# A change to a kernel

A Trainium2 kernel in raw Bass for eight cores. Each change is traced through the code before it is run; then its result is given, and at the end why.

## The inputs

The reference program's inputs, by name, type and shape, before any split over the cores:

~~~text
L0_attn_x: float32 [8, 4096, 1024]
L0_attn_Wg: float32 [1536, 1024]
L0_attn_Wi: float32 [1536, 1024]
L0_attn_conv_w: float32 [1536, 1, 4]
L0_attn_conv_b: float32 [1536]
L0_attn_lru_Wi: float32 [1536, 1536]
L0_attn_lru_bi: float32 [1536]
L0_attn_lru_Wg: float32 [1536, 1536]
L0_attn_lru_bg: float32 [1536]
L0_attn_lam: float32 [1536]
L0_attn_Wo: float32 [1024, 1536]
L0_ffn_W_r: float32 [1024, 1024]
L0_ffn_W_k: float32 [1024, 1024]
L0_ffn_W_v: float32 [1024, 1024]
L0_ffn_mu_r: float32 [1024]
L0_ffn_mu_k: float32 [1024]
~~~

## The kernel

This version passes the check below. Lines that stand in the diff are not repeated here, as marked.

~~~python
import numpy as np
import concourse.bass as bass
import concourse.mybir as mybir
from contextlib import ExitStack
from concourse.bass_utils import run_bass_kernel_spmd
F32 = mybir.dt.float32
BF16 = mybir.dt.bfloat16
F16 = mybir.dt.float16
AF = mybir.ActivationFunctionType
ALU = mybir.AluOpType
D, H = 1024, 1536
ND, NH = 8, 12
N_CORES = 8
T, HT, BT = 1024, 512, 128
NB = T // BT
XP = T + 16
UP = T + 4
# ... lines 18 to 67 stand in the diff
WPOS = {(nm, j): i for i, (nm, j, _) in enumerate(WORDER)}
NKEPT = 2 * NH + ND + 2 * NH
KEPT = ("wi", "wg", "wk", "lwi", "lwg")
def build_program(S):
    NCH = S // T
    assert S % T == 0
    nc = bass.Bass("TRN2", target_bir_lowering=False)
    x_d = nc.dram_tensor("x", [D, S], F32, kind="ExternalInput")
    xt_d = nc.dram_tensor("xt", [S, D], F32, kind="ExternalInput")
    out_d = nc.dram_tensor("out", [D, S], F32, kind="ExternalOutput")
    cvec_d = nc.dram_tensor("cvec", [128, 112], F32, kind="ExternalInput")
    w_in = {nm: nc.dram_tensor(nm, [nb * 128, K], F32, kind="ExternalInput")
            for nm, (nb, K) in GEOM.items()}
    w_scr = {nm: nc.dram_tensor(nm + "_s", [GEOM[nm][0] * 128, GEOM[nm][1]], BF16,
                                kind="Internal") for nm in KEPT}
    stack = ExitStack()
    def sb(name, shape, dt):
        return stack.enter_context(nc.sbuf_tensor(name, shape, dt))
    xn = [sb(f"xn{i}", [128, ND * XP], BF16) for i in range(2)]
    xs = sb("xs", [128, ND * T], BF16)
    ka = sb("ka", [128, ND * T], BF16)
    y = sb("y", [128, NH * T], BF16)
    gg = sb("gg", [128, NH * T], BF16)
    u = sb("u", [128, N_U * UP], BF16)
    hist = sb("hist", [128, NH * 4], BF16)
# ... lines 93 to 104 stand in the diff
    s_half, bi_h, bg_h, hc = (sc[:, k * NH:(k + 1) * NH] for k in range(4))
    omu = sc[:, 4 * NH:]
    cb = sb("cb", [128, 2], F32)
    bst = sb("bst", [128, 2 * 12], F32)
    mv = sb("mv", [128, NB * 2], F32)
# ... lines 110 to 117 stand in the diff
    d_f = [sem(f"d_f{b}") for b in range(NB)]
    d_w = [sem(f"d_w{s}") for s in range(RING)]
    d_xt = [sem(f"d_xt{s}") for s in range(N_XT)]
    d_tp = [sem(f"d_tp{s}") for s in range(N_XTN)]
    d_xa = [sem(f"d_xa{s}") for s in range(N_XA)]
    d_o = [sem(f"d_o{s}") for s in range(N_XA)]
    d_s = [sem(f"d_s{s}") for s in range(RING)]
    p = sem("p")
    p_t = sem("p_t")
    g_id = sem("g_id")
    v_ms = sem("v_ms")
    v_bs = sem("v_bs")
    v_mv = sem("v_mv")
    v_rs = sem("v_rs")
    v_ln = sem("v_ln")
    v_ev = sem("v_ev")
    v_cc = sem("v_cc")
    v_y = sem("v_y")
    v_xr = sem("v_xr")
    v_xk = sem("v_xk")
    v_halo = sem("v_halo")
    v_ig = sem("v_ig")
    v_xb = sem("v_xb")
    v_scan = sem("v_scan")
    v_hc = sem("v_hc")
    v_gh = sem("v_gh")
    v_e = sem("v_e")
    v_xe = sem("v_xe")
    v_o = sem("v_o")
    a_c = sem("a_c")
    a_sd = sem("a_sd")
    a_xtn = sem("a_xtn")
    a_ev = sem("a_ev")
    a_hr = sem("a_hr")
    a_u = sem("a_u")
    a_w3 = sem("a_w3")
    a_hs = sem("a_hs")
    a_re = sem("a_re")
    a_ka = sem("a_ka")
    a_gg = sem("a_gg")
    a_sr = sem("a_sr")
    a_sk = sem("a_sk")
    a_ti = sem("a_ti")
    a_tg = sem("a_tg")
    a_al = sem("a_al")
    a_sq = sem("a_sq")
    a_be = sem("a_be")
# ... lines 165 to 175 stand in the diff
        b = (j % N_U) * UP + lo
        return u[:, b:b + n]
    def tokens(c, b):
        if c == 0 and b >= N_XT:
            return xa[:, (b - N_XT) * D:(b - N_XT + 1) * D]
        s = b if c == 0 else (NB * (c - 1) + b) % N_XT
        return xt[:, s * D:(s + 1) * D]
    def normal(b):
        return xtn[:, (b % N_XTN) * D:(b % N_XTN + 1) * D]
    def wslot(c, m):
        return (NW * c + m) % RING
    def wview(c, nm, j):
        s = wslot(c, WPOS[nm, j])
        return ring[:, s * H: s * H + GEOM[nm][1]]
    def landed(n, slots):
        return 16 * (n // slots + 1)
    def tokens_landed(e, c, b):
        if c == 0:
            e.wait_ge(d_f[b], 16)
# ... lines 195 to 213 stand in the diff
    def ln_set(c, b):
        if c == 0:
            return b + 1
# ... lines 217 to 308 stand in the diff
            st = bst[:, 12 * (i % 2):12 * (i % 2) + 12]
            tokens_landed(e, c, b)
            if i >= 2:
                e.wait_ge(v_mv, i - 1)
            for k in range(2):
                e.bn_stats(st[:, 6 * k:6 * k + 6], tokens(c, b)[:, k * 512:(k + 1) * 512]
                           ).then_inc(v_bs, 1)
            if c > 0:
                e.wait_ge(a_sd, ln_set(c - 1, b))
                e.wait_ge(v_ln, ln_set(c - 1, b))
            e.wait_ge(v_bs, 2 * i + 2)
            e.bn_aggr(mv[:, 2 * b:2 * b + 2], st).then_inc(v_mv, 1)
        def scales(c, lo, hi):
            e.wait_ge(v_mv, NB * c + hi)
            e.wait_ge(a_sd, ln_set(c, lo))
            if c > 0:
                e.wait_ge(a_xtn, NB * (c - 1) + hi)
            e.reciprocal(rstd[:, lo:hi], sd[:, lo:hi]).then_inc(v_rs, 1)
            e.wait_ge(v_rs, ln_set(c, lo))
# ... lines 328 to 407 stand in the diff
        e.memset(hist[:], 0.0).then_inc(v_ms, 1)
        e.memset(xn_tiles(0, 0, ND, 15, 1), 0.0).then_inc(v_ms, 1)
        e.wait_ge(v_ms, 5)
        stats(0, 0)
        for b in range(NB):
# ... lines 413 to 429 stand in the diff
                for b in range(3):
                    stats(c + 1, b)
# ... lines 432 to 461 stand in the diff
        def normalize(c, b):
            i = NB * c + b
            e.wait_ge(v_ln, ln_set(c, b))
            if i >= NB + N_XTN:
                n = i - NB - N_XTN
                e.wait_ge(d_tp[n % N_XTN], landed(n, N_XTN))
            elif i >= N_XTN:
                e.wait_ge(p_t, 2 * (i - N_XTN) + 2)
            e.activation(normal(b), tokens(c, b), AF.Identity,
                         bias=nmr[:, b:b + 1], scale=rstd[:, b:b + 1]
                         ).then_inc(a_xtn, 1)
        def deviation(c, lo, hi):
            e.wait_ge(v_mv, NB * c + hi)
            if c > 0:
# ... lines 476 to 593 stand in the diff
        e.activation(s_half, cv[:, 60:72], AF.Exp).then_inc(a_c, 1)
        e.wait_ge(a_c, 1)
        e.activation(s_half, s_half, AF.Ln, bias=1.0).then_inc(a_c, 1)
        e.wait_ge(a_c, 2)
        e.activation(s_half, s_half, AF.Copy, scale=-4.0).then_inc(a_c, 1)
        e.activation(bi_h, cv[:, 72:84], AF.Copy, scale=0.5).then_inc(a_c, 1)
        e.activation(bg_h, cv[:, 84:96], AF.Copy, scale=0.5).then_inc(a_c, 1)
        e.activation(omu, cv[:, 96:112], AF.Copy, scale=-1.0, bias=1.0
                     ).then_inc(a_c, 1)
        e.wait_ge(a_c, 6)
        deviation(0, 0, 1)
        for b in range(NB + 1):
            if b + 1 < NB:
# ... lines 607 to 631 stand in the diff
                    deviation(c + 1, 0, 3)
                elif 3 <= j < 6:
                    normalize(c + 1, j - 3)
                elif j == 6:
# ... lines 636 to 662 stand in the diff
        e.memset(ident[:], 1.0).then_inc(g_id, 1)
        e.wait_ge(g_id, 1)
        e.affine_select(ident[:], ident[:], [[-1, 128]], ALU.is_equal, 0.0, base=0,
                        channel_multiplier=1).then_inc(g_id, 1)
        for c in range(NCH):
            for m, (nm, j, _) in enumerate(WORDER):
# ... lines 669 to 678 stand in the diff
                    src = w_in[nm]
                else:
                    src = w_scr[nm]
                    if c == 1:
                        e.wait_ge(d_s[m % RING], landed(m, RING))
                e.dma_start(wview(c, nm, j), src.ap()[j * 128:(j + 1) * 128, :]
                            ).then_inc(d_w[s], 16)
    def sync_program(e):
        def load_tokens(c, b):
            n = NB * (c - 1) + b
            if n >= N_XT:
                e.wait_ge(a_xtn, NB + n - N_XT + 1)
            else:
                e.wait_ge(a_xtn, n + 1)
            t0 = c * T + b * BT
            e.dma_start(tokens(c, b), xt_d.ap()[t0:t0 + BT, :]
                        ).then_inc(d_xt[n % N_XT], 16)
        def transpose_block(c, b):
# ... lines 697 to 716 stand in the diff
                e.wait_ge(d_w[m % RING], landed(m, RING))
                e.dma_start(w_scr[nm].ap()[j * 128:(j + 1) * 128, :],
                            wview(0, nm, j)).then_inc(d_s[m % RING], 16)
        e.dma_start(cv[:], cvec_d.ap()[:, :]).then_inc(d_cv, 16)
        for b in range(NB):
            e.dma_start(tokens(0, b), xt_d.ap()[b * BT:(b + 1) * BT, :]
                        ).then_inc(d_f[b], 16)
        for c in range(NCH):
            last = c + 1 == NCH
            if c == 0:
                store_weights(0, NH)
            if not last:
                for b in range(N_XT):
                    load_tokens(c + 1, b)
            if c == 0:
                store_weights(NH, 2 * NH + ND)
            if not last:
                for b in range(NB // 2):
                    transpose_block(c + 1, b)
                    load_tokens(c + 1, b + N_XT)
                    if c == 0:
                        store_weights(2 * NH + ND + 2 * b, 2 * NH + ND + 2 * b + 2)
            if c == 0:
                store_weights(2 * NH + ND + NB, NKEPT)
                e.wait_ge(a_xtn, NB)
            for i in range(N_XA):
                load_residual(c, i)
            for s, step in enumerate(TAIL):
                if not last and s == 0:
                    transpose_block(c + 1, 4)
                    load_tokens(c + 1, NB - 1)
                elif not last and 2 <= s < 5:
# ... lines 749 to 761 stand in the diff
        blk.vector(vector_program)
        blk.gpsimd(gpsimd_program)
        blk.sync(sync_program)
    return nc
def _blk(W, nb, K):
    a = np.asarray(W, dtype=np.float32).reshape(nb, 128, K // 128, 128)
    a = a.transpose(0, 3, 2, 1)
    return np.ascontiguousarray(a.reshape(nb * 128, K))
def make_inputs(x_b, Wg, Wi, conv_w, conv_b, lru_Wi, lru_bi, lru_Wg, lru_bg,
                lam, Wo, W_r, W_k, W_v, mu_r, mu_k):
    cv = np.zeros((128, 112), np.float32)
    cv[:, 0:48] = np.asarray(conv_w, np.float32).reshape(NH, 128, 4) \
        .transpose(1, 0, 2).reshape(128, 48)
    cv[:, 48:60] = np.asarray(conv_b, np.float32).reshape(NH, 128).T
    cv[:, 60:72] = np.asarray(lam, np.float32).reshape(NH, 128).T
    cv[:, 72:84] = np.asarray(lru_bi, np.float32).reshape(NH, 128).T
    cv[:, 84:96] = np.asarray(lru_bg, np.float32).reshape(NH, 128).T
    cv[:, 96:104] = np.asarray(mu_r, np.float32).reshape(ND, 128).T
    cv[:, 104:112] = np.asarray(mu_k, np.float32).reshape(ND, 128).T
    shared = {
        "cvec": cv,
        "wg": _blk(Wg, NH, D),
        "wi": _blk(Wi, NH, D),
        "lwi": _blk(lru_Wi, NH, H),
        "lwg": _blk(lru_Wg, NH, H),
        "wo": _blk(Wo, ND, H),
        "wr": _blk(W_r, ND, D),
        "wk": _blk(W_k, ND, D),
        "wv": _blk(W_v, ND, D),
    }
    m = dict(shared)
    m["x"] = np.ascontiguousarray(np.asarray(x_b, np.float32).T)
    m["xt"] = np.ascontiguousarray(np.asarray(x_b, np.float32))
    return m
def kernel(L0_attn_x, L0_attn_Wg, L0_attn_Wi, L0_attn_conv_w, L0_attn_conv_b,
           L0_attn_lru_Wi, L0_attn_lru_bi, L0_attn_lru_Wg, L0_attn_lru_bg,
           L0_attn_lam, L0_attn_Wo, L0_ffn_W_r, L0_ffn_W_k, L0_ffn_W_v,
           L0_ffn_mu_r, L0_ffn_mu_k):
    x = np.asarray(L0_attn_x, np.float32)
    B, S, _ = x.shape
    nc = build_program(S)
    in_maps = []
    for b in range(B):
        in_maps.append(make_inputs(
            x[b], L0_attn_Wg, L0_attn_Wi, L0_attn_conv_w, L0_attn_conv_b,
            L0_attn_lru_Wi, L0_attn_lru_bi, L0_attn_lru_Wg, L0_attn_lru_bg,
            L0_attn_lam, L0_attn_Wo, L0_ffn_W_r, L0_ffn_W_k, L0_ffn_W_v,
            L0_ffn_mu_r, L0_ffn_mu_k))
    res = run_bass_kernel_spmd(nc, in_maps, core_ids=list(range(N_CORES)))
    out = np.stack([np.ascontiguousarray(np.asarray(r["out"]).T)
                    for r in res.results], axis=0)
    return out.astype(np.float32)
~~~

## The check

Each version is built for the chip and then run in the instruction-level simulator with its race detector on. The run must end, and the outputs must be finite and agree with the reference within bounds. A version can fail by a data race, a semaphore race, a deadlock, NaN or inf, wrong values, a read of memory that it has not written, or a refusal by the build. The simulator fills memory that was never written with NaN and refuses most reads of bytes that still belong to an earlier tile. The race detector takes semaphore waits and drains, with what follows from them, as order. Queue order serves between TensorE's matmuls and transposes, except in the row-tile case below; on another engine it does not order a compute instruction's write after an earlier compute instruction's read, whatever the distance. It also counts as data races, when nothing orders them, two engines on one PSUM bank and 32-partition quadrant, reads included; two matmuls from different row tiles of one tiling mode into one bank and quadrant; and two Pool instructions in which different Q7 cores both read or both write the same 16 partitions, the cores being counted from each operand's start partition. A wait on an engine's compute instruction covers its earlier compute instructions. Most reads of SBUF or PSUM bytes last written under another tensor's name are refused, padding included.

## Change 1, to the kernel above

~~~diff
--- before.py
+++ after.py
@@ -18,50 +18,52 @@
 RING = 7
 LAG = 3
 AHEAD = 2
-N_U, N_XT, N_XTN, N_XA, N_TMP, N_AL, N_TT, N_TG = 3, 3, 2, 10, 3, 6, 7, 2
-BATCHES = ((0, 4), (4, 8), (8, 12), (12, 16), (16, 20), (20, 22), (22, 24))
+N_U, N_XT, N_XTN, N_XA, N_TMP, N_AL, N_TT, N_TG = 2, 3, 2, 5, 2, 3, 3, 1
+BATCHES = ((0, 2), (2, 4), (4, 6), (6, 8), (8, 10), (10, 11), (11, 12))
 GEOM = {
     "wi": (NH, D), "wr": (ND, D), "wg": (NH, D),
     "lwi": (NH, H), "lwg": (NH, H),
     "wk": (ND, D), "wv": (ND, D), "wo": (ND, H),
 }
-G_K, G_L, G_TAIL = 48, 64, 112
-def g_u(j, h):
-    return 4 * j + 2 * h
-def g_g(j, h):
-    return 4 * j + 2 * h + 1
+P_K, P_L, P_TAIL = 24, 32, 56
 def tail_steps():
-    steps = [[("r", j, h) for j in range(AHEAD) for h in range(2)]]
+    steps = [[("r", j) for j in range(AHEAD)]]
     for s in range(ND + LAG):
         step = []
-        for h in range(2):
-            if s < ND:
-                step.append(("v", s, h))
-            if s + AHEAD < ND:
-                step.append(("r", s + AHEAD, h))
+        if s < ND:
+            step.append(("v", s))
+        if s + AHEAD < ND:
+            step.append(("r", s + AHEAD))
         if s >= LAG:
-            step += [("o", s - LAG, 0), ("o", s - LAG, 1)]
+            step.append(("o", s - LAG))
         steps.append(step)
     return steps
 TAIL = tail_steps()
 LN_SETS = ((0, 3), (3, 4), (4, 7), (7, 8))
-G_T = {}
+P_T = {}
 for _step in TAIL:
     for _t in _step:
-        G_T[_t] = G_TAIL + len(G_T)
-T_G = {n: t for t, n in G_T.items()}
-NG = G_TAIL + len(G_T)
+        P_T[_t] = P_TAIL + len(P_T)
+T_P = {n: t for t, n in P_T.items()}
+NP = P_TAIL + len(P_T)
+NG = 2 * NP
+def first_done(n):
+    if n < P_K:
+        return 4 * (n // 2) + n % 2 + 1
+    return 2 * n + 1
+def pair_done(n):
+    if n < P_K:
+        return 4 * (n // 2) + n % 2 + 3
+    return 2 * n + 2
 def weight_order():
     o = []
     for j in range(NH):
-        o += [("wi", j, g_u(j, 1)), ("wg", j, g_g(j, 1))]
-    o += [("wk", j, G_K + 2 * j + 1) for j in range(ND)]
+        o += [("wi", j, 2 * j), ("wg", j, 2 * j + 1)]
+    o += [("wk", j, P_K + j) for j in range(ND)]
     for j in range(NH):
-        o += [("lwi", j, G_L + 4 * j + 2), ("lwg", j, G_L + 4 * j + 3)]
+        o += [("lwi", j, P_L + 2 * j), ("lwg", j, P_L + 2 * j + 1)]
     for step in TAIL:
-        for kind, j, h in step:
-            if h == 0:
-                o.append(("w" + kind, j, G_T[kind, j, 1]))
+        o += [("w" + kind, j, P_T[kind, j]) for kind, j in step]
     return o
 WORDER = weight_order()
 NW = len(WORDER)
@@ -93,12 +95,12 @@
     ring = sb("ring", [128, RING * H], BF16)
     xt = sb("xt_sb", [128, N_XT * D], F32)
     xtn = sb("xtn", [128, N_XTN * D], BF16)
-    xa = sb("xa", [128, N_XA * HT], F32)
-    tmp = sb("tmp", [128, N_TMP * HT], F32)
-    al = sb("al", [128, N_AL * HT], F32)
-    sh = sb("sh", [128, 2 * HT], F32)
-    tt = sb("tt", [128, N_TT * HT], F16)
-    tg = sb("tg", [128, N_TG * HT], F16)
+    xa = sb("xa", [128, N_XA * T], F32)
+    tmp = sb("tmp", [128, N_TMP * T], F32)
+    al = sb("al", [128, N_AL * T], F32)
+    sh = sb("sh", [128, T], F32)
+    tt = sb("tt", [128, N_TT * T], F16)
+    tg = sb("tg", [128, N_TG * T], F16)
     cv = sb("cv", [128, 112], F32)
     ident = sb("ident", [128, 128], BF16)
     sc = sb("sc", [128, 4 * NH + 2 * ND], F32)
@@ -110,8 +112,8 @@
     sd = sb("sd", [128, NB], F32)
     rstd = sb("rstd", [128, NB], F32)
     nmr = sb("nmr", [128, NB], F32)
-    psum = [stack.enter_context(nc.psum_tensor(f"pb{i}", [128, HT], F32))
-            for i in range(8)]
+    psum = [stack.enter_context(nc.psum_tensor(f"pb{i}", [128, T], F32))
+            for i in range(4)]
     def sem(name):
         return stack.enter_context(nc.semaphore("sem_" + name))
     d_cv = sem("d_cv")
@@ -165,11 +167,13 @@
     a_tr = sem("a_tr")
     def half(buf, j, h):
         return buf[:, j * T + h * HT: j * T + (h + 1) * HT]
+    def tile(buf, j):
+        return buf[:, j * T:(j + 1) * T]
     def slot(buf, i, n):
-        return buf[:, (i % n) * HT:(i % n + 1) * HT]
-    def xnv(c, j, h, back=0):
-        b = j * XP + 16 + h * HT - back
-        return xn[c % 2][:, b:b + HT]
+        return buf[:, (i % n) * T:(i % n + 1) * T]
+    def xnv(c, j, lo, n):
+        b = j * XP + 16 + lo
+        return xn[c % 2][:, b:b + n]
     def xn_tiles(c, lo, hi, col, n):
         return xn[c % 2].rearrange("p (j n) -> p j n", j=ND)[:, lo:hi, col:col + n]
     def uv(j, lo, n):
@@ -195,19 +199,18 @@
         else:
             n = NB * (c - 1) + b
             e.wait_ge(d_xt[n % N_XT], landed(n, N_XT))
-    def on_vector(b, k):
-        return k == 1 and b % 2 == 1
+    def on_vector(b):
+        return b in (2, 5)
     EV = {}
     for b in range(NB):
-        for k in range(2):
-            EV[b, k] = 1 + len([t for t in EV if on_vector(*t) == on_vector(b, k)])
-    def first_evicted(e, b, k):
-        e.wait_ge(v_ev if on_vector(b, k) else a_ev, EV[b, k])
-    def evict_first(e, b, k):
-        e.wait_ge(p_t, 2 * b + k + 1)
-        src = psum[2 * (b % 4) + k][:, :].rearrange("p (j n) -> p j n", j=4)
-        dst = xn_tiles(0, 4 * k, 4 * k + 4, 16 + b * BT, BT)
-        if on_vector(b, k):
+        EV[b] = 1 + len([t for t in EV if on_vector(t) == on_vector(b)])
+    def first_evicted(e, b):
+        e.wait_ge(v_ev if on_vector(b) else a_ev, EV[b])
+    def evict_first(e, b):
+        e.wait_ge(p_t, b + 1)
+        src = psum[2 + b % 2].rearrange("p (j n) -> p j n", j=ND)
+        dst = xn_tiles(0, 0, ND, 16 + b * BT, BT)
+        if on_vector(b):
             e.tensor_copy(dst, src).then_inc(v_ev, 1)
         else:
             e.activation(dst, src, AF.Copy).then_inc(a_ev, 1)
@@ -217,92 +220,95 @@
         return NB + 4 * (c - 1) + [lo <= b < hi for lo, hi in LN_SETS].index(True) + 1
     def xn_landed(e, c, h):
         if c == 0:
-            for b, k in ((4 * h + 3, 0), (4 * h + 3, 1)):
-                first_evicted(e, b, k)
+            for b in ((2, 3), (5, 7))[h]:
+                first_evicted(e, b)
             return
         for b in (4 * h + 2, 4 * h + 3):
             n = NB * (c - 1) + b
             e.wait_ge(d_tp[n % N_XTN], landed(n, N_XTN))
     def tensor_program(e):
-        def bank_free(c, n):
-            n -= 8
+        def banks_free(c, n):
+            n -= 4
             if n < 0:
-                c, n = c - 1, n + NG
+                c, n = c - 1, n + NP
             if c < 0:
                 return
-            if n < G_K:
-                e.wait_ge(a_gg if n % 2 else a_w3, 24 * c + n // 2 + 1)
-            elif n < G_L:
-                e.wait_ge(a_re, 16 * c + n - G_K + 1)
-            elif n < G_TAIL:
-                e.wait_ge(a_tg if n % 2 else a_ti, 24 * c + (n - G_L) // 2 + 1)
+            if n < P_K:
+                e.wait_ge(a_gg if n % 2 else a_w3, 12 * c + n // 2 + 1)
+            elif n < P_L:
+                e.wait_ge(a_re, 8 * c + n - P_K + 1)
+            elif n < P_TAIL:
+                e.wait_ge(a_tg if n % 2 else a_ti, 12 * c + (n - P_L) // 2 + 1)
             else:
-                kind, j, h = T_G[n]
-                if kind == "r":
-                    e.wait_ge(a_tr, 16 * c + 2 * j + h + 1)
-                elif kind == "v":
-                    e.wait_ge(v_e, 16 * c + 2 * j + h + 1)
-                else:
-                    e.wait_ge(v_o, 16 * c + 2 * j + h + 1)
+                kind, j = T_P[n]
+                e.wait_ge({"r": a_tr, "v": v_e, "o": v_o}[kind], 8 * c + j + 1)
         def group(c, n, nm, j, h, moving, ready):
-            m = WPOS[nm, j]
             if h == 0:
+                m = WPOS[nm, j]
                 e.wait_ge(d_w[wslot(c, m)], landed(NW * c + m, RING))
-            bank_free(c, n)
+                banks_free(c, n)
             w = wview(c, nm, j)
             nk = GEOM[nm][1] // 128
             for k in range(nk):
-                if j == 0 and ready is not None:
+                if j == 0 and h == 0 and ready is not None:
                     ready(k)
-                mm = e.matmul(psum[n % 8][:, :], w[:, k * 128:(k + 1) * 128],
-                              moving(k), start=(k == 0), stop=(k == nk - 1))
+                mm = e.matmul(psum[n % 4][:, h * HT:(h + 1) * HT],
+                              w[:, k * 128:(k + 1) * 128], moving(k, h),
+                              start=(k == 0), stop=(k == nk - 1))
             mm.then_inc(p, 1)
-        e.wait_ge(g_id, 2)
-        for b in range(NB):
+        def transpose_first(b):
             e.wait_ge(a_xtn, b + 1)
+            if b >= 2:
+                first_evicted(e, b - 2)
             for j in range(ND):
-                if b >= 4 and j % 4 == 0:
-                    first_evicted(e, b - 4, j // 4)
-                q = j % 4
-                mm = e.matmul(psum[2 * (b % 4) + j // 4][:, q * 128:(q + 1) * 128],
+                mm = e.matmul(psum[2 + b % 2][:, j * BT:(j + 1) * BT],
                               normal(b)[:, j * 128:(j + 1) * 128], ident[:, :],
                               start=True, stop=True)
-                if q == 3:
-                    mm.then_inc(p_t, 1)
+            mm.then_inc(p_t, 1)
+        e.wait_ge(g_id, 2)
+        for b in range(4):
+            transpose_first(b)
         for c in range(NCH):
             for j in range(NH):
                 for h in range(2):
                     if j == 0:
-                        if c == 0 and h == 0:
-                            first_evicted(e, 5, 0)
-                            first_evicted(e, 5, 1)
                         xn_landed(e, c, h)
-                    group(c, g_u(j, h), "wi", j, h, lambda k: xnv(c, k, h), None)
-                    group(c, g_g(j, h), "wg", j, h, lambda k: xnv(c, k, h), None)
+                    group(c, 2 * j, "wi", j, h,
+                          lambda k, h: xnv(c, k, h * HT, HT), None)
+                    if c == 0 and j == 0 and h == 0:
+                        transpose_first(4)
+                        transpose_first(5)
+                    group(c, 2 * j + 1, "wg", j, h,
+                          lambda k, h: xnv(c, k, h * HT, HT), None)
+                    if c == 0 and j == 0 and h == 0:
+                        transpose_first(6)
+                        transpose_first(7)
+                        first_evicted(e, 5)
+                        first_evicted(e, 7)
             for j in range(ND):
                 for h in range(2):
-                    group(c, G_K + 2 * j + h, "wk", j, h,
-                          lambda k: half(xs, k, h),
-                          lambda k: e.wait_ge(v_xk, 16 * c + 8 * h + k + 1))
+                    group(c, P_K + j, "wk", j, h, lambda k, h: half(xs, k, h),
+                          lambda k: e.wait_ge(v_xk, 8 * c + k + 1))
             for j in range(NH):
                 for h in range(2):
-                    q = 2 * j + h
-                    group(c, G_L + 2 * q, "lwi", j, h, lambda k: half(y, k, h),
-                          lambda k: e.wait_ge(v_y, 24 * c + 2 * k + h + 1))
-                    group(c, G_L + 2 * q + 1, "lwg", j, h,
-                          lambda k: half(y, k, h), None)
+                    group(c, P_L + 2 * j, "lwi", j, h, lambda k, h: half(y, k, h),
+                          lambda k: e.wait_ge(v_y, 12 * c + k + 1))
+                for h in range(2):
+                    group(c, P_L + 2 * j + 1, "lwg", j, h,
+                          lambda k, h: half(y, k, h), None)
             for step in TAIL:
-                for kind, j, h in step:
-                    n = G_T[kind, j, h]
-                    if kind == "r":
-                        group(c, n, "wr", j, h, lambda k: half(xs, k, h),
-                              lambda k: e.wait_ge(v_xr, 16 * c + 8 * h + k + 1))
-                    elif kind == "v":
-                        group(c, n, "wv", j, h, lambda k: half(ka, k, h),
-                              lambda k: e.wait_ge(a_ka, 16 * c + 2 * k + h + 1))
-                    else:
-                        group(c, n, "wo", j, h, lambda k: half(gg, k, h),
-                              lambda k: e.wait_ge(v_gh, 24 * c + 2 * k + h + 1))
+                for kind, j in step:
+                    for h in range(2):
+                        n = P_T[kind, j]
+                        if kind == "r":
+                            group(c, n, "wr", j, h, lambda k, h: half(xs, k, h),
+                                  lambda k: e.wait_ge(v_xr, 8 * c + k + 1))
+                        elif kind == "v":
+                            group(c, n, "wv", j, h, lambda k, h: half(ka, k, h),
+                                  lambda k: e.wait_ge(a_ka, 8 * c + k + 1))
+                        else:
+                            group(c, n, "wo", j, h, lambda k, h: half(gg, k, h),
+                                  lambda k: e.wait_ge(v_gh, 12 * c + k + 1))
     def vector_program(e):
         def stats(c, b):
             i = NB * c + b
@@ -328,80 +334,74 @@
             e.scalar_tensor_tensor(nmr[:, lo:hi], mv[:, 2 * lo:2 * hi:2], -1.0,
                                    rstd[:, lo:hi], ALU.mult, ALU.mult
                                    ).then_inc(v_ln, 1)
-        def shift_k(c, i):
-            j, h = i % 8, i // 8
-            e.wait_ge(a_sk, 16 * c + i + 1)
-            e.scalar_tensor_tensor(half(xs, j, h), xnv(c, j, h),
-                                   cv[:, 104 + j:105 + j], slot(sh, i, 2),
-                                   ALU.mult, ALU.add).then_inc(v_xk, 1)
-        def shift_r(c, i):
-            j, h = i % 8, i // 8
-            e.wait_ge(a_sr, 16 * c + i + 1)
-            e.scalar_tensor_tensor(half(xs, j, h), xnv(c, j, h),
-                                   cv[:, 96 + j:97 + j], slot(sh, i, 2),
-                                   ALU.mult, ALU.add).then_inc(v_xr, 1)
-        def conv(c, j, h):
-            i = 24 * c + 2 * j + h
-            t = slot(tmp, 2 * j + h, N_TMP)
+        def shift_k(c, j):
+            e.wait_ge(a_sk, 8 * c + j + 1)
+            e.scalar_tensor_tensor(tile(xs, j), xnv(c, j, 0, T), cv[:, 104 + j:105 + j],
+                                   sh[:, :], ALU.mult, ALU.add).then_inc(v_xk, 1)
+        def shift_r(c, j):
+            e.wait_ge(a_sr, 8 * c + j + 1)
+            e.scalar_tensor_tensor(tile(xs, j), xnv(c, j, 0, T), cv[:, 96 + j:97 + j],
+                                   sh[:, :], ALU.mult, ALU.add).then_inc(v_xr, 1)
+        def conv(c, j):
+            i = 12 * c + j
+            t = slot(tmp, j, N_TMP)
             e.wait_ge(a_w3, i + 1)
             for tap in (2, 1):
                 if tap == 1:
                     e.wait_ge(v_cc, 2 * i + 1)
-                e.scalar_tensor_tensor(t, uv(j, h * HT + tap, HT),
+                e.scalar_tensor_tensor(t, uv(j, tap, T),
                                        cv[:, 4 * j + tap:4 * j + tap + 1], t,
                                        ALU.mult, ALU.add).then_inc(v_cc, 1)
             e.wait_ge(v_cc, 2 * i + 2)
-            e.scalar_tensor_tensor(half(y, j, h), uv(j, h * HT, HT),
-                                   cv[:, 4 * j:4 * j + 1], t,
+            e.scalar_tensor_tensor(tile(y, j), uv(j, 0, T), cv[:, 4 * j:4 * j + 1], t,
                                    ALU.mult, ALU.add).then_inc(v_y, 1)
-        def recur(c, q):
-            j, h = q // 2, q % 2
-            i = 24 * c + q
-            b = slot(tmp, q, N_TMP)
+        def recur(c, j):
+            i = 12 * c + j
+            b = slot(tmp, j, N_TMP)
             e.wait_ge(a_be, i + 1)
-            e.scalar_tensor_tensor(b, slot(tt, 40 * c + q, N_TT), 1.0, b,
+            e.scalar_tensor_tensor(b, slot(tt, 20 * c + j, N_TT), 1.0, b,
                                    ALU.add, ALU.mult).then_inc(v_ig, 1)
             e.wait_ge(v_ig, i + 1)
-            e.tensor_mul(b, b, half(y, j, h)).then_inc(v_xb, 1)
+            e.tensor_mul(b, b, tile(y, j)).then_inc(v_xb, 1)
             e.wait_ge(v_xb, i + 1)
-            if h == 0:
-                first = hc[:, j:j + 1]
-                if c > 0:
-                    e.wait_ge(v_hc, 12 * (c - 1) + j + 1)
-            else:
-                o = ((q - 1) % N_TMP) * HT + HT - 1
-                first = tmp[:, o:o + 1]
-                e.wait_ge(v_scan, i)
-            e.tensor_tensor_scan(b, slot(al, q, N_AL), b, first, ALU.mult, ALU.add
-                                 ).then_inc(v_scan, 1)
+            if c > 0:
+                e.wait_ge(v_hc, 12 * (c - 1) + j + 1)
+            e.tensor_tensor_scan(b, slot(al, j, N_AL), b, hc[:, j:j + 1],
+                                 ALU.mult, ALU.add).then_inc(v_scan, 1)
             e.wait_ge(v_scan, i + 1)
-            if h == 1:
-                e.tensor_copy(hc[:, j:j + 1], b[:, HT - 1:HT]).then_inc(v_hc, 1)
+            e.tensor_copy(hc[:, j:j + 1], b[:, T - 1:T]).then_inc(v_hc, 1)
             e.wait_ge(a_gg, i + 1)
-            e.tensor_mul(half(gg, j, h), half(gg, j, h), b).then_inc(v_gh, 1)
-        def gated(c, j, h):
-            i = 2 * j + h
-            r = 16 * c + i
-            t = slot(tmp, i, N_TMP)
-            if i >= N_TMP:
+            e.tensor_mul(tile(gg, j), tile(gg, j), b).then_inc(v_gh, 1)
+        def gated(c, j):
+            r = 8 * c + j
+            n = P_T["v", j]
+            t = slot(tmp, j, N_TMP)
+            if j >= N_TMP:
                 e.wait_ge(v_xe, r - N_TMP + 1)
             else:
-                e.wait_ge(v_gh, 24 * c + 24)
+                e.wait_ge(v_gh, 12 * c + 12)
             e.wait_ge(a_tr, r + 1)
-            e.wait_ge(p, NG * c + G_T["v", j, h] + 1)
-            e.scalar_tensor_tensor(t, slot(tt, 40 * c + 24 + i, N_TT), 1.0,
-                                   psum[G_T["v", j, h] % 8][:, :], ALU.add, ALU.mult
+            e.wait_ge(p, NG * c + pair_done(n))
+            e.scalar_tensor_tensor(t, slot(tt, 20 * c + 12 + j, N_TT), 1.0,
+                                   psum[n % 4][:, :], ALU.add, ALU.mult
                                    ).then_inc(v_e, 1)
             e.wait_ge(v_e, r + 1)
             e.wait_ge(d_xa[r % N_XA], landed(r, N_XA))
             a = slot(xa, r, N_XA)
             e.tensor_add(a, a, t).then_inc(v_xe, 1)
-        def output(c, j, h):
-            r = 16 * c + 2 * j + h
+        def output(c, j):
+            r = 8 * c + j
+            n = P_T["o", j]
             a = slot(xa, r, N_XA)
-            e.wait_ge(p, NG * c + G_T["o", j, h] + 1)
             e.wait_ge(v_xe, r + 1)
-            e.tensor_add(a, a, psum[G_T["o", j, h] % 8][:, :]).then_inc(v_o, 1)
+            if r + 1 < 8 * NCH:
+                e.wait_ge(p, NG * c + pair_done(n))
+                e.tensor_add(a, a, psum[n % 4][:, :]).then_inc(v_o, 1)
+                return
+            e.wait_ge(p, NG * c + first_done(n))
+            e.tensor_add(a[:, :HT], a[:, :HT], psum[n % 4][:, :HT]).then_inc(v_o, 1)
+            e.wait_ge(p, NG * c + pair_done(n))
+            e.tensor_add(a[:, HT:], a[:, HT:], psum[n % 4][:, HT:]).then_inc(v_o, 1)
         e.memset(cb[:, 0:1], 0.25 * 1.000001).then_inc(v_ms, 1)
         e.memset(cb[:, 1:2], 1e-5).then_inc(v_ms, 1)
         e.memset(hc, 0.0).then_inc(v_ms, 1)
@@ -413,17 +413,14 @@
             if b + 1 < NB:
                 stats(0, b + 1)
             scales(0, b, b + 1)
-            if b >= 2 and on_vector(b - 1, 1):
-                evict_first(e, b - 1, 1)
-        evict_first(e, NB - 1, 1)
+            if b >= 1 and on_vector(b - 1):
+                evict_first(e, b - 1)
         for c in range(NCH):
             last = c + 1 == NCH
             for j in range(NH):
-                conv(c, j, 0)
-                conv(c, j, 1)
+                conv(c, j)
                 if j < ND:
-                    shift_k(c, 2 * j)
-                    shift_k(c, 2 * j + 1)
+                    shift_k(c, j)
             if not last:
                 e.tensor_copy(xn_tiles(c + 1, 0, ND, 15, 1),
                               xn_tiles(c, 0, ND, 15 + T, 1)).then_inc(v_halo, 1)
@@ -432,30 +429,29 @@
                 scales(c + 1, 0, 3)
                 stats(c + 1, 3)
                 scales(c + 1, 3, 4)
-            for i in range(4):
-                shift_r(c, i)
-            for lo, hi in BATCHES:
-                for q in range(lo, hi):
-                    recur(c, q)
-                    if hi < 20 and q >= lo + 2:
-                        i = hi + 2 * (q - lo - 2)
-                        if i < 16:
-                            shift_r(c, i)
-                            shift_r(c, i + 1)
-                    if last:
-                        continue
-                    if 9 <= q < 12:
-                        stats(c + 1, q - 5)
-                    elif q == 15:
-                        scales(c + 1, 4, 7)
-                    elif q == 21:
-                        stats(c + 1, 7)
+            shift_r(c, 0)
+            shift_r(c, 1)
+            for j in range(NH):
+                recur(c, j)
+                if j + 2 < ND:
+                    shift_r(c, j + 2)
+                if last:
+                    continue
+                if j == 4:
+                    stats(c + 1, 4)
+                elif j == 5:
+                    stats(c + 1, 5)
+                    stats(c + 1, 6)
+                elif j == 7:
+                    scales(c + 1, 4, 7)
+                elif j == 10:
+                    stats(c + 1, 7)
             for s, step in enumerate(TAIL):
-                for kind, j, h in step:
+                for kind, j in step:
                     if kind == "v":
-                        gated(c, j, h)
+                        gated(c, j)
                     elif kind == "o":
-                        output(c, j, h)
+                        output(c, j)
                 if not last and s == 1:
                     scales(c + 1, 7, 8)
     def scalar_program(e):
@@ -476,118 +472,112 @@
                 e.wait_ge(v_rs, ln_set(c - 1, hi - 1))
             e.activation(sd[:, lo:hi], mv[:, 2 * lo + 1:2 * hi:2], AF.Sqrt,
                          bias=cb[:, 1:2]).then_inc(a_sd, 1)
-        def shift_k(c, i):
-            j, h = i % 8, i // 8
-            if i >= 2:
-                e.wait_ge(v_xk, 16 * c + i - 1)
+        def shift_k(c, j):
+            if j >= 1:
+                e.wait_ge(v_xk, 8 * c + j)
             elif c > 0:
-                e.wait_ge(v_xr, 16 * c)
+                e.wait_ge(v_xr, 8 * c)
                 e.wait_ge(v_halo, c)
-            xn_landed(e, c, h)
-            e.activation(slot(sh, i, 2), xnv(c, j, h, 1), AF.Copy,
+            for h in range(2):
+                xn_landed(e, c, h)
+            e.activation(sh[:, :], xnv(c, j, -1, T), AF.Copy,
                          scale=omu[:, ND + j:ND + j + 1]).then_inc(a_sk, 1)
-        def shift_r(c, i):
-            j, h = i % 8, i // 8
-            if i >= 2:
-                e.wait_ge(v_xr, 16 * c + i - 1)
+        def shift_r(c, j):
+            if j >= 1:
+                e.wait_ge(v_xr, 8 * c + j)
             else:
-                e.wait_ge(v_xk, 16 * c + 16)
-            e.activation(slot(sh, i, 2), xnv(c, j, h, 1), AF.Copy,
+                e.wait_ge(v_xk, 8 * c + 8)
+            e.activation(sh[:, :], xnv(c, j, -1, T), AF.Copy,
                          scale=omu[:, j:j + 1]).then_inc(a_sr, 1)
-        def restore(c, j):
+        def evict_u(c, j):
+            i = 12 * c + j
+            n = 2 * j
             if j >= N_U:
-                e.wait_ge(v_y, 24 * c + 2 * (j - N_U) + 2)
+                e.wait_ge(v_y, i - N_U + 1)
             elif c > 0:
-                e.wait_ge(v_y, 24 * c)
+                e.wait_ge(v_y, 12 * c)
             if c > 0:
                 e.wait_ge(a_hs, 12 * (c - 1) + j + 1)
             e.activation(uv(j, 0, 3), hist[:, 4 * j:4 * j + 3], AF.Copy
                          ).then_inc(a_hr, 1)
-        def save(c, j):
-            e.wait_ge(a_u, 24 * c + 2 * j + 2)
-            e.wait_ge(a_hr, 12 * c + j + 1)
+            e.wait_ge(p, NG * c + pair_done(n))
+            e.activation(uv(j, 3, T), psum[n % 4][:, :], AF.Copy).then_inc(a_u, 1)
+            if j >= N_TMP:
+                e.wait_ge(v_y, i - N_TMP + 1)
+            elif c > 0:
+                e.wait_ge(v_xe, 8 * c)
+            e.activation(slot(tmp, j, N_TMP), psum[n % 4][:, :], AF.Identity,
+                         bias=cv[:, 48 + j:49 + j], scale=cv[:, 4 * j + 3:4 * j + 4]
+                         ).then_inc(a_w3, 1)
+            e.wait_ge(a_u, i + 1)
+            e.wait_ge(a_hr, i + 1)
             e.activation(hist[:, 4 * j:4 * j + 3], uv(j, T, 3), AF.Copy
                          ).then_inc(a_hs, 1)
-        def evict_u(c, j, h):
-            i = 24 * c + 2 * j + h
-            n = g_u(j, h)
-            e.wait_ge(p, NG * c + n + 1)
-            e.activation(uv(j, 3 + h * HT, HT), psum[n % 8][:, :], AF.Copy
-                         ).then_inc(a_u, 1)
-            if 2 * j + h >= N_TMP:
-                e.wait_ge(v_y, i - N_TMP + 1)
-            elif c > 0:
-                e.wait_ge(v_xe, 16 * c)
-            e.activation(slot(tmp, 2 * j + h, N_TMP), psum[n % 8][:, :], AF.Identity,
-                         bias=cv[:, 48 + j:49 + j], scale=cv[:, 4 * j + 3:4 * j + 4]
-                         ).then_inc(a_w3, 1)
-        def gelu(c, j, h):
-            n = g_g(j, h)
-            e.wait_ge(p, NG * c + n + 1)
-            e.activation(half(gg, j, h), psum[n % 8][:, :], AF.Gelu).then_inc(a_gg, 1)
-        def square_k(c, j, h):
-            i = 16 * c + 2 * j + h
-            n = G_K + 2 * j + h
+        def gelu(c, j):
+            n = 2 * j + 1
+            e.wait_ge(p, NG * c + pair_done(n))
+            e.activation(tile(gg, j), psum[n % 4][:, :], AF.Gelu).then_inc(a_gg, 1)
+        def square_k(c, j):
+            i = 8 * c + j
+            n = P_K + j
             t = slot(al, i % 2, N_AL)
-            e.wait_ge(p, NG * c + n + 1)
-            if 2 * j + h >= 2:
+            e.wait_ge(p, NG * c + pair_done(n))
+            if j >= 2:
                 e.wait_ge(a_ka, i - 1)
             elif c > 0:
-                e.wait_ge(v_scan, 24 * c)
-            e.activation(t, psum[n % 8][:, :], AF.Relu).then_inc(a_re, 1)
+                e.wait_ge(v_scan, 12 * c)
+            e.activation(t, psum[n % 4][:, :], AF.Relu).then_inc(a_re, 1)
             e.wait_ge(a_re, i + 1)
-            e.activation(half(ka, j, h), t, AF.Square, scale=0.7071067811865476
+            e.activation(tile(ka, j), t, AF.Square, scale=0.7071067811865476
                          ).then_inc(a_ka, 1)
         def tt_free(n):
             n -= N_TT
             if n < 0:
                 return
-            c, k = divmod(n, 40)
-            if k < 24:
-                e.wait_ge(v_ig, 24 * c + k + 1)
+            c, k = divmod(n, 20)
+            if k < 12:
+                e.wait_ge(v_ig, 12 * c + k + 1)
             else:
-                e.wait_ge(v_e, 16 * c + k - 24 + 1)
-        def gates(c, q):
-            j = q // 2
-            i = 24 * c + q
-            n = G_L + 2 * q
-            tt_free(40 * c + q)
-            e.wait_ge(p, NG * c + n + 1)
-            e.activation(slot(tt, 40 * c + q, N_TT), psum[n % 8][:, :], AF.Tanh,
+                e.wait_ge(v_e, 8 * c + k - 12 + 1)
+        def gates(c, j):
+            i = 12 * c + j
+            n = P_L + 2 * j
+            tt_free(20 * c + j)
+            e.wait_ge(p, NG * c + pair_done(n))
+            e.activation(slot(tt, 20 * c + j, N_TT), psum[n % 4][:, :], AF.Tanh,
                          bias=bi_h[:, j:j + 1], scale=0.5).then_inc(a_ti, 1)
             if i >= N_TG:
                 e.wait_ge(a_al, i - N_TG + 1)
-            e.wait_ge(p, NG * c + n + 2)
-            e.activation(slot(tg, q, N_TG), psum[(n + 1) % 8][:, :], AF.Tanh,
+            e.wait_ge(p, NG * c + pair_done(n + 1))
+            e.activation(slot(tg, i, N_TG), psum[(n + 1) % 4][:, :], AF.Tanh,
                          bias=bg_h[:, j:j + 1], scale=0.5).then_inc(a_tg, 1)
             if i >= N_AL:
                 e.wait_ge(v_scan, i - N_AL + 1)
                 e.wait_ge(a_sq, i - N_AL + 1)
-            if q < N_AL:
-                e.wait_ge(a_ka, 16 * c + 16)
+            if j < N_AL:
+                e.wait_ge(a_ka, 8 * c + 8)
             e.wait_ge(a_tg, i + 1)
             sh_j = s_half[:, j:j + 1]
-            e.activation(slot(al, q, N_AL), slot(tg, q, N_TG), AF.Exp, bias=sh_j,
+            e.activation(slot(al, j, N_AL), slot(tg, i, N_TG), AF.Exp, bias=sh_j,
                          scale=sh_j).then_inc(a_al, 1)
-        def root(c, q):
-            i = 24 * c + q
-            b = slot(tmp, q, N_TMP)
+        def root(c, j):
+            i = 12 * c + j
+            b = slot(tmp, j, N_TMP)
             e.wait_ge(a_al, i + 1)
-            if q >= N_TMP:
+            if j >= N_TMP:
                 e.wait_ge(v_gh, i - N_TMP + 1)
-                e.wait_ge(v_scan, i - N_TMP + 2)
+                e.wait_ge(v_hc, i - N_TMP + 1)
             else:
-                e.wait_ge(v_y, 24 * c + 24)
-            e.activation(b, slot(al, q, N_AL), AF.Square).then_inc(a_sq, 1)
+                e.wait_ge(v_y, 12 * c + 12)
+            e.activation(b, slot(al, j, N_AL), AF.Square).then_inc(a_sq, 1)
             e.wait_ge(a_sq, i + 1)
             e.activation(b, b, AF.Sqrt, bias=cb[:, 0:1], scale=-0.25
                          ).then_inc(a_be, 1)
-        def tanh_r(c, j, h):
-            i = 2 * j + h
-            n = G_T["r", j, h]
-            tt_free(40 * c + 24 + i)
-            e.wait_ge(p, NG * c + n + 1)
-            e.activation(slot(tt, 40 * c + 24 + i, N_TT), psum[n % 8][:, :], AF.Tanh,
+        def tanh_r(c, j):
+            n = P_T["r", j]
+            tt_free(20 * c + 12 + j)
+            e.wait_ge(p, NG * c + pair_done(n))
+            e.activation(slot(tt, 20 * c + 12 + j, N_TT), psum[n % 4][:, :], AF.Tanh,
                          scale=0.5).then_inc(a_tr, 1)
         e.wait_ge(d_cv, 16)
         e.wait_ge(v_ms, 5)
@@ -607,25 +597,17 @@
                 deviation(0, b + 1, b + 2)
             if b < NB:
                 normalize(0, b)
-            if b > 0:
-                for k in range(2):
-                    if not on_vector(b - 1, k):
-                        evict_first(e, b - 1, k)
+            if b > 0 and not on_vector(b - 1):
+                evict_first(e, b - 1)
         for c in range(NCH):
             last = c + 1 == NCH
             for j in range(NH):
-                restore(c, j)
-                evict_u(c, j, 0)
-                gelu(c, j, 0)
-                evict_u(c, j, 1)
-                save(c, j)
-                gelu(c, j, 1)
+                evict_u(c, j)
+                gelu(c, j)
                 if j < ND:
-                    shift_k(c, 2 * j)
-                    shift_k(c, 2 * j + 1)
+                    shift_k(c, j)
             for j in range(ND):
-                for h in range(2):
-                    square_k(c, j, h)
+                square_k(c, j)
                 if last:
                     continue
                 if j == 2:
@@ -636,27 +618,25 @@
                     deviation(c + 1, 3, 4)
                 elif j == 7:
                     normalize(c + 1, 3)
-            done = 0
             for lo, hi in BATCHES:
-                for q in range(lo, hi):
-                    gates(c, q)
-                    if done < 16:
-                        shift_r(c, done)
-                        done += 1
-                for q in range(lo, hi):
-                    root(c, q)
+                for j in range(lo, hi):
+                    gates(c, j)
+                    if j < ND:
+                        shift_r(c, j)
+                for j in range(lo, hi):
+                    root(c, j)
                 if last:
                     continue
-                if hi == 16:
+                if hi == 8:
                     deviation(c + 1, 4, 7)
-                elif hi == 20:
+                elif hi == 10:
                     normalize(c + 1, 4)
-                elif hi == 24:
+                elif hi == 12:
                     deviation(c + 1, 7, 8)
             for s, step in enumerate(TAIL):
-                for kind, j, h in step:
+                for kind, j in step:
                     if kind == "r":
-                        tanh_r(c, j, h)
+                        tanh_r(c, j)
                 if not last and 2 <= s < 5:
                     normalize(c + 1, s + 3)
     def gpsimd_program(e):
@@ -669,10 +649,10 @@
                 i = NW * c + m
                 s = wslot(c, m)
                 if c == 0 and m < 3:
-                    e.wait_ge(d_f[(4, 6, 7)[m]], 16)
+                    e.wait_ge(d_f[(2, 4, 7)[m]], 16)
                 if i >= RING:
                     cb_, mb = divmod(i - RING, NW)
-                    e.wait_ge(p, NG * cb_ + WORDER[mb][2] + 1)
+                    e.wait_ge(p, NG * cb_ + pair_done(WORDER[mb][2]))
                     if cb_ == 0 and mb < NKEPT:
                         e.wait_ge(d_s[s], landed(mb, RING))
                 if c == 0 or m >= NKEPT:
@@ -697,20 +677,24 @@
             e.wait_ge(a_xtn, NB * c + b + 1)
             e.dma_start_transpose(xn_tiles(c, 0, ND, 16 + b * BT, BT), normal(b)
                                   ).then_inc(d_tp[b % N_XTN], 16)
-        def load_residual(c, i):
-            r = 16 * c + i
+        def load_residual(c, j):
+            r = 8 * c + j
             if r >= N_XA:
                 e.wait_ge(d_o[r % N_XA], landed(r - N_XA, N_XA))
-            j, t0 = i // 2, c * T + (i % 2) * HT
             e.dma_start(slot(xa, r, N_XA),
-                        x_d.ap()[j * 128:(j + 1) * 128, t0:t0 + HT]
+                        x_d.ap()[j * 128:(j + 1) * 128, c * T:(c + 1) * T]
                         ).then_inc(d_xa[r % N_XA], 16)
-        def store_out(c, j, h):
-            r = 16 * c + 2 * j + h
-            t0 = c * T + h * HT
+        def store_out(c, j):
+            r = 8 * c + j
+            a = slot(xa, r, N_XA)
+            o = out_d.ap()[j * 128:(j + 1) * 128, c * T:(c + 1) * T]
             e.wait_ge(v_o, r + 1)
-            e.dma_start(out_d.ap()[j * 128:(j + 1) * 128, t0:t0 + HT],
-                        slot(xa, r, N_XA)).then_inc(d_o[r % N_XA], 16)
+            if r + 1 < 8 * NCH:
+                e.dma_start(o, a).then_inc(d_o[r % N_XA], 16)
+                return
+            e.dma_start(o[:, :HT], a[:, :HT]).then_inc(d_o[r % N_XA], 16)
+            e.wait_ge(v_o, r + 2)
+            e.dma_start(o[:, HT:], a[:, HT:]).then_inc(d_o[r % N_XA], 16)
         def store_weights(lo, hi):
             for m in range(lo, hi):
                 nm, j, _ = WORDER[m]
@@ -749,13 +733,12 @@
                     transpose_block(c + 1, s + 3)
                 if s > LAG:
                     j = s - LAG - 1
-                    for h in range(2):
-                        store_out(c, j, h)
-                    for i in (2 * j + N_XA, 2 * j + N_XA + 1):
-                        if i < 16:
-                            load_residual(c, i)
+                    store_out(c, j)
+                    if j + N_XA < ND:
+                        load_residual(c, j + N_XA)
         for s in range(N_XA):
-            e.wait_ge(d_o[s], 16 * len(range(s, 16 * NCH, N_XA)))
+            n = len(range(s, 8 * NCH, N_XA)) + ((8 * NCH - 1) % N_XA == s)
+            e.wait_ge(d_o[s], 16 * n)
     with nc.Block() as blk:
         blk.tensor(tensor_program)
         blk.scalar(scalar_program)
~~~

### Trace

Step 1. The hunks in order.
- Constants: N_U, N_XA, N_TMP, N_AL, N_TT, N_TG and BATCHES change. Numbering goes from half groups to pairs (P_K, P_L, P_TAIL, P_T), with `first_done` and `pair_done`; weight order now carries pair numbers.
- Buffers: xa, tmp, al, sh, tt, tg are counted in T columns. PSUM becomes four tensors [128, 1024] F32.
- Helpers: `tile` is new; `slot` and `xnv` change width.
- First-chunk eviction: `on_vector(b)`, EV, `first_evicted`, `evict_first` go from half blocks to blocks on `psum[2 + b % 2]`; semaphores p_t, a_ev, v_ev.
- Tensor program: `banks_free`, `group`, `transpose_first`, loop order; semaphores p and p_t.
- Vector and scalar programs: one instruction per tile instead of two, with new counts on v_*, a_*.
- Pool: the early load gates, and the ring wait through `pair_done`.
- Sync: residual loads and stores per tile, the last store split in two; d_xa, d_o.

Step 2. Space. Bytes per partition: xa 10·512·4 = 20480 against 5·1024·4 = 20480. tmp 6144 to 8192. al 12288 both. sh 4096 both. tt 7168 to 6144. tg 2048 both. u 3·1028·2 = 6168 to 4112. The net is 2048 − 1024 − 2056, which shrinks. PSUM is 4 · 4 KiB = 16 KiB per partition, exactly the eight banks. No refusal for space is in view.

Step 3. Do the pair counts on p match the issue order? For j of wi/wg the order is (2j,h0), (2j+1,h0), (2j,h1), (2j+1,h1), giving p = 4j+1, 4j+2, 4j+3, 4j+4. `first_done(2j)` = 4j+1 and `pair_done(2j)` = 4j+3; `pair_done(2j+1)` = 4j+4. At n = 24 the first half gives 49 = 2·24+1 and the second 50. NG = 2·NP carries the chunk offset. The numbers agree.

Step 4. Is each matmul inside one bank? `psum[n % 4][:, h * HT:(h + 1) * HT]` is 512 fp32, 2 KiB, starting at byte 0 or 2048. A transpose output is 128 columns at j·128, so j = 0..3 lie in the first bank and 4..7 in the second. `start=True` on each clears only bits, and nothing accumulates over these columns. The Trainium skill's page on PSUM says a first matmul clears bits and not data, so the earlier transposes in the bank survive.

Step 5. Who guards the PSUM tensors at the first chunk? EV: blocks 0, 1, 3, 4, 6, 7 are scalar numbers 1 to 6; blocks 2 and 5 are vector numbers 1 and 2. Block b reuses the tensor of b−2, guarded by `first_evicted(e, b - 2)`. Pairs 2 and 3 take psum[2] and psum[3]; `first_evicted(e, 7)` is a_ev ≥ 6, which covers block 6 as well. `xn_landed` at h = 0 waits v_ev ≥ 1 and a_ev ≥ 3, blocks 0 to 3. On the reader side these hold.

Step 6. Who else waits on p_t? Its increments changed. Before: `if q == 3: mm.then_inc(p_t, 1)`, once at j = 3 and once at j = 7, so two per block. After: the line `mm.then_inc(p_t, 1)` stands after the j loop of `transpose_first`, so one per block. `evict_first` was changed to match: `e.wait_ge(p_t, b + 1)`. The other reader is `normalize` in the scalar program. It stands between the hunk that ends at old line 461 and the one that begins at 476, so it is unchanged:
`elif i >= N_XTN: e.wait_ge(p_t, 2 * (i - N_XTN) + 2)`.
N_XTN stays 2. Block i reuses the xtn slot of block i−2, and in the old counting 2(i−2)+2 meant that block i−2 was fully transposed. In the new counting that is p_t ≥ i−1.

Step 7. Is the excess only a stricter wait, or a cycle? The first trips, chunk 0, with i = b:
- b = 0 and b = 1: no p_t wait in `normalize`. a_xtn reaches 2. The transposes of blocks 0 and 1 take p_t to 2. The scalar queue then evicts block 0 after p_t ≥ 1.
- b = 2: the wait is 2·0+2 = 2, blocks 0 and 1. These need a_xtn ≥ 2, which is met. `normalize(0, 2)` runs; a_xtn = 3. Block 1 is evicted. `transpose_first(2)` needs a_xtn ≥ 3 and a_ev ≥ 1, both met, so p_t = 3.
- b = 3: the wait is 2·1+2 = 4. The fourth increment comes only from `transpose_first(3)`, which begins with `e.wait_ge(a_xtn, b + 1)`, that is a_xtn ≥ 4. The fourth a_xtn increment is that of `normalize(0, 3)` itself, standing behind the wait.
So the scalar queue waits for the tensor queue and the tensor queue for the scalar queue.

Step 8. Can anything else raise p_t or a_xtn? The whole tensor program is inside the diff and increments p_t in `transpose_first` only. Blocks 4 to 7 are called after `transpose_first(3)` and the first wi group on the same queue, so they cannot come first. a_xtn is incremented in `normalize` alone among the printed lines, and later calls stand behind the blocked one in the scalar queue. The branch `i >= NB + N_XTN` begins at 10 and does not apply to 3. The cycle is closed on every schedule.

Step 9. Does another fault come before it? Until the stop, scalar reads psum[2] for block 0 after p_t ≥ 1, while TensorE writes psum[3] for block 1; different banks. Block 2 enters psum[2] after a_ev ≥ 1. Vector evicts block 2 after p_t ≥ 3 through `evict_first(e, b - 1)` at b = 3, with no writer left in that tensor. The destinations in xn are disjoint 128-column ranges. No race is seen in this stretch.

Step 10. The remaining places, briefly. xa holds tokens of blocks 3 to 7 in (b−3)·1024, five slots of 1024, which fit exactly. The last output splits into two v_o increments, 8·NCH and 8·NCH+1, and `store_out` waits r+1 and r+2 for them; the final d_o count adds one for that slot. In `recur`, the carry goes through hc: the scan waits v_hc of the previous chunk, and the copy waits v_scan. `root` waits v_hc before it rewrites tmp, which covers the copy's read. These lie after the stop and do not change the order of faults.

Step 11. Weighing. The one certain fault is the stale factor 2 in the p_t wait of `normalize`: block 3 asks for four transposed blocks where only three can exist. It is met in the opening of chunk 0, before any weight matmul, on every schedule, and no value or race fault precedes it on the printed lines. The forecast is that the run stops with the scalar queue at p_t ≥ 4 and the tensor queue at a_xtn ≥ 4.

Verdict before the run: it deadlocks (chance of passing: 2 in 100).

### Result

The version deadlocked.

~~~text
DeadlockException: Deadlock detected!
simulate(): machine quiescent with 5 timeline(s) still parked — deadlock:
  Core 0: ACT waits for PE, PE waits for ACT.
  Core 0: ACT is stuck at I-7150 (EventSemaphore, just before kernel.py:466): sem_p_t (Sem139) is 3 and must be >= 4. PE I-84 (Matmult, kernel.py:264) would add 1, but comes 9 instructions after I-75, where PE is stuck; 4 more instructions would add to it.
  Core 0: PE is stuck at I-75 (EventSemaphore, just before kernel.py:264): sem_a_xtn (Sem162) is 3 and must be >= 4. ACT I-7151 (Activation, kernel.py:466) would add 1, but comes 1 instruction after I-7150, where ACT is stuck; 28 more instructions would add to it.
  Core 0: DVE is stuck at I-9196 (EventSemaphore, just before kernel.py:332): sem_a_sd (Sem161) is 5 and must be >= 6. ACT I-7153 (Activation, kernel.py:473) would add 1, but comes 3 instructions after I-7150, where ACT is stuck; 14 more instructions would add to it.
  Core 0: SP is stuck at I-11517 (EventSemaphore, just before kernel.py:702): sem_d_w0 (Sem109) is 16 and must be >= 32. PL I-10756 (DMACopy, kernel.py:664) would add 16, but comes 2 instructions after I-10754, where PL is stuck; 44 more instructions would add to it.
  Core 0: PL is stuck at I-10754 (EventSemaphore, just before kernel.py:664): sem_p (Sem138) is 0 and must be >= 3. PE I-95 (Matmult, kernel.py:255) would add 1, but comes 20 instructions after I-75, where PE is stuck; 639 more instructions would add to it.
~~~

## Trying a fix

Steps 6 to 8 found this fault. ACT's `sem_p_t` is 3 and must be >= 4; PE's `sem_a_xtn` is 3 and must be >= 4: block 3 of `normalize` against `transpose_first(3)`. The repair must give that wait one count per block.

~~~diff
--- before.py
+++ after.py
@@ -463,5 +463,5 @@
                 e.wait_ge(d_tp[n % N_XTN], landed(n, N_XTN))
             elif i >= N_XTN:
-                e.wait_ge(p_t, 2 * (i - N_XTN) + 2)
+                e.wait_ge(p_t, i - N_XTN + 1)
             e.activation(normal(b), tokens(c, b), AF.Identity,
                          bias=nmr[:, b:b + 1], scale=rstd[:, b:b + 1]
~~~

Block 3 now waits for p_t >= 2, already supplied by blocks 0 and 1. Items 8 and 9 wait for 7 and 8, within the total of 8, so each slot is still read before its rewrite. No space or count is added. The risk is a fault the stop had hidden in the pair numbering, the smaller buffers or the split last output; the printed counts and slot guards hold there, which makes a pass likely. Chance of passing: 88 in 100.

The patched version passed the check.

The run confirms that one count per block in `normalize` is enough to end the run with correct outputs; the patched version was not run on a chip. The patch cures the fault. It still holds each early xtn slot until its block is transposed, and gives up no overlap and no part of the change. No other printed place needs mending. The pair numbering, the smaller buffers and the split last output passed together; no run tested one alone.

## Why change 1 failed

The deciding rule comes from the code: a wait must count what its producer increments. Before the change each block added two counts to p_t, so the same line in `normalize` meant that block i−2 was transposed, and its slot in xtn was free.

A chip would likely hang too (not run): the waits are in the program, and the Trainium skill's page on debugging hangs lists unsatisfiable semaphore waits as a cause.

The trace in hindsight. Steps 6 and 7 decided it, and they hold. One remark is false: step 10 says that its places lie after the stop, yet the message has DVE at a_sd ≥ 6, the wait of `scales(0, 5, 6)`, so `stats` had already read the tokens of blocks 3 to 6 in xa. The forecast does not rest on it. Step 8 limits its claim about a_xtn to the printed lines; these hold the whole scalar program, in the kernel and the diff together, and the message agrees, since the next increment comes from the activation behind ACT's wait. Step 11's claim that no weight matmul ran is borne out by where PE stood, ahead of the first wi group; sem_p at 0 alone would show only that no group had finished. The trace named no second fault. The closures in steps 3, 5 and 10 concern for the most part code after the stop; the patched version keeps those lines and passed in the simulator.

To carry over. When a change alters how many times a producer increments a semaphore per block, recompute every wait on that semaphore, including those in functions that the diff leaves alone. Test the first trip on which the wait applies and the next one, since here block 2 passed and block 3 did not.
